# A change to a kernel

A Trainium2 kernel in raw Bass. Each change is traced through the code before it is run; then its result is given, and at the end why.

## The inputs

From the reference program:

~~~python
kernel_name = 'mk_conv_attn_hybrid_d4_conv_nhwc256_r4_a59cac'
~~~

The reference program's inputs, by name, type and shape:

~~~text
x: float32 [2, 16, 16, 64]
L0_conv_qkv_w: float32 [64, 192]
L0_conv_qkv_b: float32 [192]
L0_conv_rpb: float32 [8, 13, 13]
L0_conv_proj_w: float32 [64, 64]
L0_conv_proj_b: float32 [64]
L0_conv_g1_w: float32 [64, 16]
L0_conv_g1_b: float32 [16]
L0_conv_g2_w: float32 [16, 1]
L0_conv_g2_b: float32 [1]
L0_conv_ln_g: float32 [64]
L0_conv_ln_b: float32 [64]
L1_conv_gamma: float32 [64]
L1_conv_beta: float32 [64]
L1_conv_Wq: float32 [64, 64]
L1_conv_bq: float32 [64]
L1_conv_Wk: float32 [64, 64]
L1_conv_bk: float32 [64]
L1_conv_Wv: float32 [64, 64]
L1_conv_bv: float32 [64]
L1_conv_Wp: float32 [64, 64]
L1_conv_bp: float32 [64]
L2_attn_Wqkv: float32 [3, 64, 192]
L2_attn_Wproj: float32 [64, 64]
L2_attn_bproj: float32 [64]
L2_ffn_gate_w: float32 [64, 8]
L2_ffn_gate_b: float32 [8]
L2_ffn_W1: float32 [8, 64, 128]
L2_ffn_b1: float32 [8, 128]
L2_ffn_W2: float32 [8, 128, 64]
L2_ffn_b2: float32 [8, 64]
L3_attn_fc_w: float32 [64, 64]
L3_attn_fc_b: float32 [64]
L3_attn_score_w: float32 [64]
L3_ffn_U_i: float32 [64, 64]
L3_ffn_V_i: float32 [64, 64]
L3_ffn_b_i: float32 [64]
L3_ffn_U_f: float32 [64, 64]
L3_ffn_V_f: float32 [64, 64]
L3_ffn_b_f: float32 [64]
L3_ffn_U_c: float32 [64, 64]
L3_ffn_V_c: float32 [64, 64]
L3_ffn_b_c: float32 [64]
L3_ffn_U_o: float32 [64, 64]
L3_ffn_V_o: float32 [64, 64]
L3_ffn_b_o: float32 [64]
~~~

## The kernel

This version passes the check below. Parts that the changes do not touch are left out, as marked.

~~~python
from contextlib import ExitStack
import concourse.bass as bass
from concourse import mybir
F32 = mybir.dt.float32
BF16 = mybir.dt.bfloat16
F16 = mybir.dt.float16
U32 = mybir.dt.uint32
ALU = mybir.AluOpType
ACT = mybir.ActivationFunctionType
AX = mybir.AxisListType
P = 128
B, SIDE, C = 2, 16, 64
N = SIDE * SIDE
HALVES = N // P
HEADS, HD, K = 8, 8, 7
BAND = 11
KEYS = BAND * SIDE
KCH = KEYS // 2
KROW0 = (0, SIDE - BAND)
APAD, BPAD = 4, 9
AROWS, BCOLS = 2 * K - 1 + 2 * APAD, 2 * K - 1 + 2 * BPAD
E, HID = 8, 128
DIL = (1, 2, 3)
UP_FIRST = 5
PADT = 3
CHUNK = 8
STEPS_IN_BODY = 2 * CHUNK
HSCALE = 256.0
GATES = "gio"
CONST = dict(ident=P, centre=P, means=B, heads=HEADS)
BANDS = dict(band=HALVES * KEYS)
LATER = dict(group=P, eighths=B, dup0=P, diff=P, iota=E, onehot=E * P)
W0 = dict(q=P, k=P, v=P, g1=32, g2=P, proj0=C, proj1=C)
W1 = dict(q=P, k=P, v=P, p=P)
W2 = {f"{n}{d}": P for d in range(3) for n in "qkv"} | dict(proj=P)
W3 = dict(gate=E, b2=C, up=E * HID, down=E * C)
W4 = dict(fc=P, s0=P, s1=P)
W5 = {f"U{g}": P for g in GATES} | {f"V{g}": P for g in GATES} | {f"b{g}": P for g in GATES}
VEC = ["bq0", "bk0", "bv0_0", "bv0_1", "bp0", "g1b", "g2b", "lng", "lnb", "gamma", "beta", "bq1", "bk1", "bv1", "bp1",
       "bp2", "fcb"] + [f"b1_{e}" for e in range(E)]
VECS = {n: 1 for n in VEC} | dict(gateb=E)
def width(columns):
    return sum(columns.values())
def cols(tile, columns, name):
    at = 0
    for n, w in columns.items():
        if n == name:
            return tile[:, at:at + w]
        at += w
    raise KeyError(name)
def build(nc, x, const, bands, later, vec, positions, w0, w1, w2, w3, w4, w5, out):
    with ExitStack() as ctx:
        def sb(name, shape, dt=F32):
            return ctx.enter_context(nc.sbuf_tensor(name, shape, dt))
        semaphores = {}
        def on(name):
            if name not in semaphores:
                semaphores[name] = ctx.enter_context(nc.semaphore("s_" + name))
            return semaphores[name]
        bank = [ctx.enter_context(nc.psum_tensor(f"bank{i}", [P, 512], F32)) for i in range(8)]
        xtm = sb("xtm", [P, HALVES, B, C])
        cst, bnd, ltr = sb("cst", [P, width(CONST)]), sb("bnd", [P, width(BANDS)]), sb("ltr", [P, width(LATER)])
        vcs = sb("vcs", [P, width(VECS)])
        w0s, w1s, w2s = sb("w0s", [P, width(W0)]), sb("w1s", [P, width(W1)]), sb("w2s", [P, width(W2)])
        w3s, w4s, w5s = sb("w3s", [P, width(W3)]), sb("w4s", [P, width(W4)]), sb("w5s", [P, width(W5)])
        bias = sb("bias", [P, HALVES, HEADS, KEYS])
        def c(name):
            for tile, columns in ((cst, CONST), (bnd, BANDS), (ltr, LATER)):
                if name in columns:
                    return cols(tile, columns, name)
        def v(name):
            return cols(vcs, VECS, name)
        xf = sb("xf", [P, N])
        q0 = sb("q0", [P, B, N])
# ... lines 75 to 121 left out
        cwp = sb("cwp", [P, 4, 3, E], BF16)
        cr1, cr2 = sb("cr1", [P, 4, E]), sb("cr2", [P, 4, E])
        idb = sb("idb", [P, P], BF16)
        oneh = sb("oneh", [3 * E, E * P], BF16)
        cwt = sb("cwt", [3 * E, B * N], BF16)
        cwf = sb("cwf", [E, B * N])
        hg = sb("hg", [P, E, B * N])
        hw = sb("hw", [P, 3, B * N])
        t3 = sb("t3", [P, N])
        x4 = sb("x4", [P, N])
        qt4 = sb("qt4", [P, N])
        sdf = sb("sdf", [P, P])
        wsig = sb("wsig", [P, N])
        junk = sb("junk", [P, 16])
        cc = sb("cc", [P, N])
        cc2 = sb("cc2", [P, N])
        t4 = sb("t4", [P, N])
        x5 = sb("x5", [P, N + 3 * CHUNK])
        vparts, vlead = sb("vparts", [P, 3, 3, P], BF16), sb("vlead", [P, 3, P], F16)
        vsc, vr1, vr2 = (sb(n, [P, 3 * P]) for n in ("vsc", "vr1", "vr2"))
        ones = sb("ones", [P, CHUNK])
        gi, go, gos = sb("gi", [P, 1]), sb("go", [P, 2]), sb("gos", [P, 1])
        cell, hc = sb("cell", [P, 1]), sb("hc", [P, 1])
        ha, hb = sb("ha", [P, 1], F16), sb("hb", [P, 1], F16)
        hs = sb("hs", [P, N + STEPS_IN_BODY])
        ysum = sb("ysum", [P, N])
        ytm = sb("ytm", [P, HALVES, B, C])
        ident = c("ident")
        dif_bank, var_bank, rs_bank = ({n: bank[3 * (n == 5) + i] for n in range(1, 6)} for i in (0, 1, 2))
        up_bank, weight_bank = (bank[0], bank[1], bank[5]), (bank[2], bank[3], bank[6])
        v2_bank = (bank[6], bank[7], bank[0])
        UNITS = [(b, qt, pair) for qt in range(HALVES) for b in range(B) for pair in range(HEADS // 2)]
        NU = len(UNITS)
        gt, tc = bank[6][:, 0:1], bank[7][:, 0:1]
        block = ctx.enter_context(nc.Block())
        @block.sync
        def _(sp):
            for b in range(B):
                sp.dma_start(xtm[:, :, b], x[b].rearrange("(h p) c -> p h c", h=HALVES)).then_inc(on("x_in"), 16)
            sp.dma_start(cst[:], const).then_inc(on("const_in"), 16)
            sp.dma_start(bnd[:], bands).then_inc(on("bands_in"), 16)
            sp.dma_start(bias[:, 1], positions[:, 1]).then_inc(on("bias_in1"), 16)
            for w, name, dram in ((ltr, "later_in", later), (w1s, "w1_in", w1), (w2s, "w2_in", w2), (w3s, "w3_in", w3),
                                  (w5s, "w5_in", w5), (w4s, "w4_in", w4)):
                sp.dma_start(w[:], dram).then_inc(on(name), 16)
            for h in range(HALVES):
                sp.wait_ge(on("y_tm"), h + 1)
                sp.dma_start(out[:, h * P:(h + 1) * P, :].rearrange("b p c -> p b c"), ytm[:, h]).then_inc(on("out"), 16)
            sp.wait_ge(on("out"), 16 * HALVES)
        @block.gpsimd
        def _(pool):
            pool.memset(q0[:], 0.0).then_inc(on("q0_zero"), 1)
            pool.memset(vch[:], 0.0).then_inc(on("vch_zero"), 1)
            pool.memset(blank[:], 0.0).then_inc(on("blank_set"), 1)
            pool.memset(kp[:], 0.0).then_inc(on("kpad_zero"), 1)
            pool.memset(vp[:], 0.0).then_inc(on("vpad_zero"), 1)
            pool.memset(x5[:], 0.0).then_inc(on("x5_zero"), 1)
            pool.memset(x3[:], 0.0).then_inc(on("x3_zero"), 1)
            pool.memset(ones[:], 1.0).then_inc(on("ones_set"), 1)
            pool.memset(epsc[:, 0:1], 1e-5).then_inc(on("eps_set"), 1)
            pool.memset(epsc[:, 1:2], 1e-3).then_inc(on("eps_set"), 1)
            for qt in range(HALVES):
                pool.wait_ge(on("bias_in%d" % qt), 16)
                if qt == 0:
                    pool.wait_ge(on("bands_in"), 16)
                for h in range(HEADS):
                    pool.tensor_tensor(bias[:, qt, h], c("band")[:, qt * KEYS:(qt + 1) * KEYS], bias[:, qt, h],
                                       ALU.subtract).then_inc(on("bias_ready"), 1)
            pool.wait_ge(on("const_in"), 16)
            pool.tensor_copy(idb[:], ident).then_inc(on("idb_ready"), 1)
            pool.wait_ge(on("later_in"), 16)
            pool.tensor_copy(oneh[:], c("onehot")[0:3 * E]).then_inc(on("oneh_ready"), 1)
            pool.wait_ge(on("w5_in"), 16)
            vw = w5s[:, 3 * P:6 * P]
            flat = vparts[:].rearrange("p a g m -> p a (g m)")
            pool.tensor_scalar(vsc[:], vw, 1.0 / HSCALE, None, ALU.mult).then_inc(on("v_split"), 1)
            pool.wait_ge(on("v_split"), 1)
            pool.tensor_copy(vlead[:].rearrange("p g m -> p (g m)"), vsc[:]).then_inc(on("v_lead"), 1)
            pool.tensor_copy(flat[:, 0], vsc[:]).then_inc(on("v_split"), 1)
            pool.wait_ge(on("v_split"), 2)
            pool.tensor_tensor(vr1[:], vsc[:], flat[:, 0], ALU.subtract).then_inc(on("v_split"), 1)
            pool.wait_ge(on("v_split"), 3)
            pool.tensor_copy(flat[:, 1], vr1[:]).then_inc(on("v_split"), 1)
            pool.wait_ge(on("v_split"), 4)
            pool.tensor_tensor(vr2[:], vr1[:], flat[:, 1], ALU.subtract).then_inc(on("v_split"), 1)
            pool.wait_ge(on("v_split"), 5)
            pool.tensor_copy(flat[:, 2], vr2[:]).then_inc(on("v_parts"), 1)
        @block.scalar
        def _(act):
            asked = [0]
            def ask_table(function):
                asked[0] += 1
                act.activation(junk[:, asked[0]:asked[0] + 1], epsc[:, 0:1], function).then_inc(on("table"), 1)
            act.dma_start(w0s[:], w0).then_inc(on("w0_in"), 16)
            act.dma_start(vcs[:], vec).then_inc(on("vec_in"), 16)
            act.dma_start(bias[:, 0], positions[:, 0]).then_inc(on("bias_in0"), 16)
            act.wait_ge(on("g1_mm"), 1)
            act.wait_ge(on("vec_in"), 16)
            act.activation(g1[:], bank[3][0:32, 0:N], ACT.Relu, bias=v("g1b")[0:32]).then_inc(on("g1_ready"), 1)
            act.wait_ge(on("vch_zero"), 1)
            act.wait_ge(on("v0_mm"), 4)
            act.activation(vch[:, :, :, 0:HD].rearrange("p a h d -> p (a h) d"),
                           bank[2][0:KCH, :].rearrange("p (a d) -> p a d", d=HD), ACT.Copy).then_inc(on("vch"), 1)
            act.wait_ge(on("g2_mm"), 1)
            act.wait_ge(on("g2bh"), 1)
            act.activation(gateh[:], bank[7][:, 0:N], ACT.Tanh, bias=g2bh[:], scale=0.5).then_inc(on("gateh"), 1)
            def numerators(u):
                act.wait_ge(on("neg_max"), 2 * u + 2)
                if u >= 5:
                    act.wait_ge(on("p_turned"), u - 4)
                for h in range(2):
                    k = 2 * u + h
                    act.activation(pr[:, u % 5, h], sc[:, u % 4, h], ACT.Exp, bias=nmx[:, k:k + 1], scale=-1.0,
                                   accum_out=sums[:, k:k + 1]).then_inc(on("p_ready"), 1)
            def turned_copy(u):
                act.wait_ge(on("p_turned"), u + 1)
                if u >= 3:
                    act.wait_ge(on("pv_mm"), u - 2)
                act.activation(pt[:, u % 3].rearrange("p a c -> p (a c)"), bank[4 + u % 2][0:KCH, :], ACT.Copy)\
                   .then_inc(on("pt_ready"), 1)
# ... lines 242 to 246 left out
            act.wait_ge(on("pv_mm"), NU)
            act.activation(of[:, 1], bank[7][:], ACT.Identity, bias=v("bv0_1")).then_inc(on("of1"), 1)
            def root(n):
                ask_table(ACT.Sqrt)
                act.wait_ge(on("dif_mm"), n)
                act.activation(sq[:], dif_bank[n][:, 0:N], ACT.Square).then_inc(on("squares"), 1)
                act.wait_ge(on("var_mm"), n)
                act.wait_ge(on("eps_set"), 2)
                act.activation(sd[:].rearrange("p h b -> p (h b)"), var_bank[n][:, 0:HALVES * B], ACT.Sqrt,
                               bias=epsc[:, 0:1]).then_inc(on("root"), 1)
            root(1)
            act.wait_ge(on("gvar"), 1)
            act.activation(gtm[:, 2:3], gtm[:, 1:2], ACT.Sqrt, scale=-1.0, bias=epsc[:, 1:2]).then_inc(on("gsd"), 1)
            act.wait_ge(on("k1_mm"), 1)
            act.activation(k1[:], bank[1][:, 0:N], ACT.Identity, bias=v("bk1")).then_inc(on("k1"), 1)
            act.wait_ge(on("v1_mm"), 1)
            act.activation(v1[:].rearrange("p a c -> p (a c)"), bank[6][:, 0:N], ACT.Copy).then_inc(on("v1"), 1)
            for u in range(4):
                act.wait_ge(on("neg_max1"), u + 1)
                act.activation(p1[:, u], bank[2 + u][:, 0:N], ACT.Exp, bias=nm1[:, u:u + 1], scale=-1.0,
                               accum_out=sm1[:, u:u + 1]).then_inc(on("p1_ready"), 1)
            act.wait_ge(on("p1_turned"), 4)
# ... lines 269 to 281 left out
            root(3)
            act.wait_ge(on("lg2"), 1)
            act.activation(eg[:], lg2[:], ACT.Exp).then_inc(on("eg"), 1)
            for e in range(E):
                act.wait_ge(on("up_mm"), e + 1)
                act.activation(hg[:, e], up_bank[e % 3][:], ACT.Gelu, bias=v(f"b1_{e}")).then_inc(on("gelu"), 1)
            act.wait_ge(on("cw_turned"), 1)
            act.activation(cwf[:], bank[4][0:E, 0:B * N], ACT.Copy).then_inc(on("cwf"), 1)
            root(4)
            ask_table(ACT.Sigmoid)
            act.wait_ge(on("fc_mm"), 1)
            act.activation(qt4[:], bank[2][:, 0:N], ACT.Tanh, bias=v("fcb")).then_inc(on("qt4"), 1)
            act.wait_ge(on("score_mm"), 1)
            act.activation(wsig[:], bank[3][:, 0:N], ACT.Sigmoid).then_inc(on("wsig"), 1)
            root(5)
            ask_table(ACT.Sigmoid)
            with act.Fori(0, N, STEPS_IN_BODY) as base:
                for u in range(STEPS_IN_BODY):
                    t, pre, at = base + u, (u // CHUNK) * 3, u % CHUNK
                    act.wait_ge(on("i_pre"), t + 1)
                    act.activation(gi[:], bank[pre + 1][:, at:at + 1], ACT.Sigmoid)
                    act.wait_ge(on("g_pre"), t + 1)
                    act.activation(gt, bank[pre][:, at:at + 1], ACT.Tanh).then_inc(on("gates"), 1)
                    act.wait_ge(on("o_pre"), t + 1)
                    act.wait_ge(on("hc_ready"), t + 1)
                    act.activation(go[:, u % 2:u % 2 + 1], bank[pre + 2][:, at:at + 1], ACT.Sigmoid)\
                       .then_inc(on("o_gate"), 1)
                    act.wait_ge(on("gates"), t + 1)
                    act.activation(tc, gt, ACT.Tanh, scale=gi[:], bias=hc[:]).then_inc(on("tanh_c"), 1)
        @block.tensor
        def _(pe):
            mm = pe.matmul
            def keep_clock(free_bank, n):
                for _ in range(n):
                    mm(free_bank[:], blank[:, 0:P], blank[:], start=True, stop=True, skip_group_check=True)
            pe.wait_ge(on("x_in"), 16 * HALVES)
            pe.wait_ge(on("const_in"), 16)
            for h in range(HALVES):
                pe.transpose(bank[7][:, h * P:(h + 1) * P], xtm[:, h].rearrange("p b c -> p (b c)"), ident)\
                  .then_inc(on("x_turned"), 1)
            pe.wait_ge(on("w0_in"), 16)
            pe.wait_ge(on("xf"), 1)
            mm(bank[0][:, 0:N], cols(w0s, W0, "q"), xf[:], start=True, stop=True).then_inc(on("q0_mm"), 1)
            mm(bank[1][:, 0:N], cols(w0s, W0, "k"), xf[:], start=True, stop=True).then_inc(on("k0_mm"), 1)
            mm(bank[3][0:32, 0:N], cols(w0s, W0, "g1"), xf[:], start=True, stop=True).then_inc(on("g1_mm"), 1)
            for qt in range(HALVES):
                for ch in range(2):
                    at = KROW0[qt] * SIDE + ch * KCH
                    mm(bank[2][0:KCH, (2 * qt + ch) * P:(2 * qt + ch + 1) * P], xf[:, at:at + KCH],
                       cols(w0s, W0, "v"), start=True, stop=True).then_inc(on("v0_mm"), 1)
            def scores(u):
                b, qt, pair = UNITS[u]
                at = KROW0[qt] * SIDE
                if u >= 4:
                    pe.wait_ge(on("neg_max"), 2 * (u - 3))
                else:
                    pe.wait_ge(on("km"), 2 * pair + 2)
                if u == 2:
                    pe.wait_ge(on("vch"), 1)
                mm(bank[u % 4][:, 0:2 * KEYS], q0[:, b, qt * P:(qt + 1) * P],
                   km[:, 2 * pair:2 * pair + 2, at:at + KEYS], start=True, stop=True).then_inc(on("s_mm"), 1)
            def turn(u):
                pe.wait_ge(on("normalised"), u + 1)
                if u >= 2:
                    pe.wait_ge(on("pt_ready"), u - 1)
                for h in range(2):
                    for ch in range(2):
                        m = pe.transpose(bank[4 + u % 2][0:KCH, (2 * h + ch) * P:(2 * h + ch + 1) * P],
                                         pr[:, u % 5, h, ch * KCH:(ch + 1) * KCH], ident)
                m.then_inc(on("p_turned"), 1)
            def values(u):
                b, qt, pair = UNITS[u]
                pe.wait_ge(on("pt_ready"), u + 1)
                for h in range(2):
                    g, j = divmod(2 * pair + h, 4)
                    for ch in range(2):
                        m = mm(bank[6 + g][32 * j:32 * (j + 1), (b * HALVES + qt) * P:(b * HALVES + qt + 1) * P],
                               vch[:, 2 * qt + ch, b * HEADS + 2 * pair + h], pt[:, u % 3, 2 * h + ch],
                               start=(ch == 0), stop=(ch == 1))
                m.then_inc(on("pv_mm"), 1)
# ... lines 362 to 382 left out
            keep_clock(bank[4], 3)
            def b_part(parity, k):
                return mm(bank[3 * parity + k][:, 0:CHUNK], w5s[:, (6 + k) * P:(7 + k) * P], ones[:],
                          start=True, stop=False, skip_group_check=True)
            def norm(n, src):
                mm(dif_bank[n][:, 0:N], c("centre"), src, start=True, stop=True).then_inc(on("dif_mm"), 1)
                keep_clock(rs_bank[n], 2)
                if n < 5:
                    keep_clock(rs_bank[n], 1)
                else:
                    b_part(0, 0)
                pe.wait_ge(on("squares"), n)
                for h in range(HALVES):
                    m = mm(var_bank[n][:, h * B:(h + 1) * B], sq[:, h * P:(h + 1) * P], c("means"), start=True, stop=True)
                m.then_inc(on("var_mm"), 1)
                if n == 5:
                    b_part(0, 1)
                    b_part(0, 2)
                keep_clock(rs_bank[n], 3)
                pe.wait_ge(on("rs"), n)
                for h in range(HALVES):
                    m = pe.transpose(rs_bank[n][:, h * P:(h + 1) * P], rsw[:, h].rearrange("p b c -> p (b c)"), ident)
                m.then_inc(on("rs_mm"), 1)
                keep_clock(var_bank[n], 2)
# ... lines 407 to 490 left out
            def up(e):
                if e >= 3:
                    pe.wait_ge(on("gelu"), e - 2)
                mm(up_bank[e % 3][:], cols(w3s, W3, "up")[:, e * HID:(e + 1) * HID], x3[:].rearrange("p b n -> p (b n)"),
                   start=True, stop=True).then_inc(on("up_mm"), 1)
            def spread_weight(e):
                if e >= 3:
                    pe.wait_ge(on("weighted"), e - 2)
                mm(weight_bank[e % 3][:], oneh[:, e * P:(e + 1) * P], cwt[:], start=True, stop=True).then_inc(on("cw_mm"), 1)
            def down(e):
                pe.wait_ge(on("weighted"), e + 1)
                for b in range(B):
                    m = mm(bank[7][b * C:(b + 1) * C, 0:N], cols(w3s, W3, "down")[:, e * C:(e + 1) * C],
                           hw[:, e % 3, b * N:(b + 1) * N], start=(e == 0), stop=False, skip_group_check=True)
                m.then_inc(on("down_mm"), 1)
            for e in range(UP_FIRST):
# ... lines 507 to 510 left out
            for h in range(HALVES):
                for b in range(B):
                    u, at = h * B + b, b * N + h * P
                    pe.transpose(cwb[0:3 * E, at:at + P], cwp[:, u].rearrange("p a e -> p (a e)"), idb[:])
                    m = pe.transpose(bank[4][0:E, at:at + P], cw[:, u], ident)
            m.then_inc(on("cw_turned"), 1)
            up(UP_FIRST)
# ... lines 518 to 524 left out
                    up(e + UP_FIRST + 1)
                if e >= 1:
                    down(e - 1)
            pe.wait_ge(on("cwf"), 1)
            for b in range(B):
                mm(bank[7][b * C:(b + 1) * C, 0:N], cols(w3s, W3, "b2")[0:E], cwf[:, b * N:(b + 1) * N],
                   start=False, stop=False, skip_group_check=True)
            down(E - 1)
            pe.wait_ge(on("t3"), 1)
            norm(4, t3[:])
            pe.wait_ge(on("w4_in"), 16)
            pe.wait_ge(on("x4"), 1)
            mm(bank[2][:, 0:N], cols(w4s, W4, "fc"), x4[:], start=True, stop=True).then_inc(on("fc_mm"), 1)
            mm(bank[4][:, 0:N], c("dup0"), x4[:], start=True, stop=True)
            mm(bank[5][:, 0:N], c("diff"), x4[:], start=True, stop=True).then_inc(on("dup_mm"), 1)
            pe.wait_ge(on("sdf"), 1)
            pe.wait_ge(on("qt4"), 1)
            mm(bank[3][:, 0:N], sdf[:], qt4[:], start=True, stop=True).then_inc(on("score_mm"), 1)
            keep_clock(bank[7], 4)
            pe.wait_ge(on("w5_in"), 16)
            pe.wait_ge(on("ones_set"), 1)
            pe.wait_ge(on("t4"), 1)
            norm(5, t4[:])
            def x_part(parity, k, start):
                return mm(bank[3 * parity + k][:, 0:CHUNK], w5s[:, k * P:(k + 1) * P], x5[:, bass.ds(start, CHUNK)],
                          start=False, stop=False, skip_group_check=True)
            def recur(parity, k, at, parts, h):
                for weight in parts:
                    m = mm(bank[3 * parity + k][:, at:at + 1], weight, h, start=False, stop=False, skip_group_check=True)
                return m
            pe.wait_ge(on("v_parts"), 1)
            pe.wait_ge(on("v_lead"), 1)
            pe.wait_ge(on("x5"), 1)
            for k in (1, 0, 2):
                x_part(0, k, 0)
            with pe.Fori(0, N, STEPS_IN_BODY) as base:
                for u in range(STEPS_IN_BODY):
                    t, parity, at = base + u, u // CHUNK, u % CHUNK
                    pe.wait_ge(on("ha_ready"), t + 1)
                    for k in (1, 0, 2):
                        recur(parity, k, at, [vparts[:, a, k] for a in range(3)], ha[:])
                    pe.wait_ge(on("hb_ready"), t + 1)
                    recur(parity, 1, at, [vlead[:, 1]], hb[:]).then_inc(on("i_pre"), 1)
                    recur(parity, 0, at, [vlead[:, 0]], hb[:]).then_inc(on("g_pre"), 1)
                    recur(parity, 2, at, [vlead[:, 2]], hb[:]).then_inc(on("o_pre"), 1)
                    if at < 3:
                        b_part(1 - parity, at)
                    elif at < 6:
                        x_part(1 - parity, at - 3, base + (parity + 1) * CHUNK)
            pe.wait_ge(on("ysum"), 1)
            for h in range(HALVES):
                pe.transpose(bank[h][:, 0:P], ysum[:, h * P:(h + 1) * P], ident).then_inc(on("y_turned"), 1)
        @block.vector
        def _(dve):
            tt, ts, stt = dve.tensor_tensor, dve.tensor_scalar, dve.scalar_tensor_tensor
            links = [0]
            def link(ins):
                links[0] += 1
                ins.then_inc(on("dve_link"), 1)
                dve.wait_ge(on("dve_link"), links[0])
            dve.wait_ge(on("x_turned"), HALVES)
            dve.tensor_copy(xf[:], bank[7][:, 0:N]).then_inc(on("xf"), 1)
            dve.wait_ge(on("vec_in"), 16)
            ts(g2bh[:], v("g2b"), 0.5, None, ALU.mult).then_inc(on("g2bh"), 1)
            dve.wait_ge(on("q0_mm"), 1)
            dve.wait_ge(on("q0_zero"), 1)
            for b in range(B):
                r = slice(b * C, (b + 1) * C)
                ts(q0[r, b], bank[0][r, 0:N], v("bq0")[r], -(HD ** -0.5), ALU.add, ALU.mult).then_inc(on("q0"), 1)
            dve.wait_ge(on("k0_mm"), 1)
            link(ts(k0[:], bank[1][:, 0:N], v("bk0"), None, ALU.add))
            for h in range(HEADS):
                ts(km[:, h], k0[:], c("heads")[:, h:h + 1], None, ALU.mult).then_inc(on("km"), 1)
            def row_min(u):
                b, qt, pair = UNITS[u]
                dve.wait_ge(on("s_mm"), u + 1)
                dve.wait_ge(on("bias_ready"), qt * HEADS + 2 * pair + 2)
                if u >= 4:
                    dve.wait_ge(on("p_ready"), 2 * (u - 3))
                for h in range(2):
                    k = 2 * u + h
                    dve.tensor_tensor_reduce(sc[:, u % 4, h], bank[u % 4][:, h * KEYS:(h + 1) * KEYS],
                                             bias[:, qt, 2 * pair + h], 1.0, 3.0e38, ALU.add, ALU.min,
                                             nmx[:, k:k + 1]).then_inc(on("neg_max"), 1)
            def normalise(u):
                k = 2 * u
                dve.wait_ge(on("p_ready"), k + 2)
                link(dve.reciprocal(rsum[:, k:k + 2], sums[:, k:k + 2]))
                for h in range(2):
                    m = ts(pr[:, u % 5, h], pr[:, u % 5, h], rsum[:, k + h:k + h + 1], None, ALU.mult)
                m.then_inc(on("normalised"), 1)
            for u in range(NU + 1):
# ... lines 617 to 620 left out
            dve.wait_ge(on("gateh"), 1)
            ts(gate[:], gateh[:], 0.5, 0.5, ALU.mult, ALU.add).then_inc(on("gate"), 1)
            dve.wait_ge(on("pv_mm"), NU - 2)
            ts(of[:, 0], bank[6][:], v("bv0_0"), None, ALU.add).then_inc(on("of0"), 1)
            dve.wait_ge(on("proj0_mm"), 1)
            dve.wait_ge(on("gate"), 1)
            link(stt(out=pg[:], in0=bank[1][:, 0:N], scalar=v("bp0"), in1=gate[:], op0=ALU.add, op1=ALU.mult))
            tt(y0[:], pg[:], xf[:], ALU.add).then_inc(on("y0"), 1)
            def norm(n, dst, done):
                dve.wait_ge(on("squares"), n)
                dve.tensor_copy(dif[:], dif_bank[n][:, 0:N]).then_inc(on("dif"), 1)
                dve.wait_ge(on("root"), n)
                link(dve.reciprocal(rs[:], sd[:]))
                dve.tensor_copy(rsw[:], rs[:][:, :, :, None].broadcast_to([P, HALVES, B, C])).then_inc(on("rs"), 1)
                dve.wait_ge(on("rs_mm"), n)
                dve.wait_ge(on("dif"), n)
                if n == 3:
                    dve.wait_ge(on("x3_zero"), 1)
                    for b in range(B):
                        r = slice(b * C, (b + 1) * C)
                        tt(dst[r, b], dif[r, :], rs_bank[n][r, 0:N], ALU.mult).then_inc(on(done), 1)
                else:
                    tt(dst, dif[:], rs_bank[n][:, 0:N], ALU.mult).then_inc(on(done), 1)
            norm(1, lno[:], "lno")
            dve.wait_ge(on("lno"), 1)
            ts(t0[:], lno[:], v("lng"), v("lnb"), ALU.mult, ALU.add).then_inc(on("t0"), 1)
            dve.wait_ge(on("t0"), 1)
            link(dve.bn_stats(st6[:], t0[:]))
# ... lines 649 to 659 left out
            link(ts(lno[:], t0[:], gtm[:, 6:7], gtm[:, 4:5], ALU.subtract, ALU.mult))
            ts(xn[:], lno[:], v("beta"), None, ALU.add).then_inc(on("xn"), 1)
            dve.wait_ge(on("q1_mm"), 1)
            ts(q1[:], bank[0][:, 0:N], v("bq1"), -(C ** -0.5), ALU.add, ALU.mult).then_inc(on("q1"), 1)
            for u in range(4):
                dve.wait_ge(on("s1_mm"), u + 1)
                dve.tensor_reduce(nm1[:, u:u + 1], bank[2 + u][:, 0:N], AX.X, ALU.min).then_inc(on("neg_max1"), 1)
            for u in range(5):
# ... lines 668 to 670 left out
                if u >= 1:
                    dve.wait_ge(on("rm1"), u)
                    ts(pn1[:, u - 1], p1[:, u - 1], rm1[:, u - 1:u], None, ALU.mult).then_inc(on("pn1"), 1)
            dve.wait_ge(on("p1_turned"), 2)
            dve.tensor_copy(pt1[:, 0].rearrange("p a c -> p (a c)"), bank[7][:]).then_inc(on("pt1_0"), 1)
            dve.wait_ge(on("o1_mm"), 1)
            ts(o1[:], bank[1][:, 0:N], v("bv1"), None, ALU.add).then_inc(on("o1"), 1)
            dve.wait_ge(on("proj1_mm"), 1)
            stt(out=t1[:], in0=bank[2][:, 0:N], scalar=v("bp1"), in1=xn[:], op0=ALU.add, op1=ALU.add)\
                .then_inc(on("t1"), 1)
            norm(2, x2[:], "x2")
            for d in range(3):
                dve.wait_ge(on("k2_ready"), d + 1)
                dve.wait_ge(on("qkv2_mm"), 2 * d + 2)
                for j in range(3):
                    s = PADT + (j - 1) * DIL[d]
                    tt(qk[:, d, j], bank[3 + d][:, 0:N], kp[:, d, s:s + N], ALU.mult).then_inc(on("qk"), 1)
            logits = bank[1][:, 0:9 * HALVES * B].rearrange("p (d j x) -> p d j x", d=3, j=3)
            dve.wait_ge(on("logit_mm"), 1)
# ... lines 690 to 704 left out
            def weighted_value(n):
                d, j = divmod(n, 3)
                s = PADT + (j - 1) * DIL[d]
                dve.wait_ge(on("w_turned"), n + 1)
                dve.wait_ge(on("v2_ready"), d + 1)
                tt(wv[:, d, j], bank[2 + n % 4][:, 0:N], vp[:, d, s:s + N], ALU.mult).then_inc(on("wv"), 1)
            def sum_two(d):
                dve.wait_ge(on("wv"), 3 * d + 2)
                tt(wa[:, d], wv[:, d, 0], wv[:, d, 1], ALU.add).then_inc(on("wa"), 1)
            for n in range(9):
                weighted_value(n)
                if n % 3 == 2:
                    sum_two(n // 3)
            dve.wait_ge(on("proj2_mm"), 1)
            stt(out=t2[:], in0=bank[6][:, 0:N], scalar=v("bp2"), in1=t1[:], op0=ALU.add, op1=ALU.add)\
                .then_inc(on("t2"), 1)
            norm(3, x3[:], "x3")
            dve.wait_ge(on("gate_mm"), 1)
            link(tt(lg[:], bank[2][:, 0:4 * E].rearrange("p (u e) -> p u e", e=E),
               v("gateb")[:, None, :].broadcast_to([P, 4, E]), ALU.add))
            link(dve.tensor_reduce(mg[:], lg[:], AX.X, ALU.max))
            tt(lg2[:], lg[:], mg[:][:, :, None].broadcast_to([P, 4, E]), ALU.subtract).then_inc(on("lg2"), 1)
            dve.wait_ge(on("eg"), 1)
            link(dve.tensor_reduce(sg[:], eg[:], AX.X, ALU.add))
            link(dve.reciprocal(rg[:], sg[:]))
            link(tt(pg3[:], eg[:], rg[:][:, :, None].broadcast_to([P, 4, E]), ALU.mult))
            for u in range(4):
                dve.max(top[:, u], pg3[:, u]).then_inc(on("top"), 1)
# ... lines 733 to 737 left out
            for k, dst in ((0, ca), (1, cb)):
                tt(dst[:], c("iota")[:, None, :].broadcast_to([P, 4, E]), topf[:, :, k:k + 1].broadcast_to([P, 4, E]),
                   ALU.is_equal).then_inc(on("picked"), 1)
            for k, dst in ((0, ca), (1, cb)):
                dve.wait_ge(on("picked"), k + 1)
                m = tt(dst[:], dst[:], top[:, :, k:k + 1].broadcast_to([P, 4, E]), ALU.mult)
            link(m)
            link(tt(cw[:], ca[:], cb[:], ALU.add))
            dve.tensor_copy(cwp[:, :, 0], cw[:]).then_inc(on("cw_parts"), 1)
            dve.wait_ge(on("cw_parts"), 1)
            link(tt(cr1[:], cw[:], cwp[:, :, 0], ALU.subtract))
            dve.tensor_copy(cwp[:, :, 1], cr1[:]).then_inc(on("cw_parts"), 1)
            dve.wait_ge(on("cw_parts"), 2)
            link(tt(cr2[:], cr1[:], cwp[:, :, 1], ALU.subtract))
            dve.tensor_copy(cwp[:, :, 2], cr2[:]).then_inc(on("cw_parts"), 1)
            dve.wait_ge(on("cw_turned"), 1)
            dve.tensor_copy(cwt[:], bank[3][:].bitcast(BF16)[0:3 * E, 0:B * N]).then_inc(on("cwt"), 1)
            for e in range(E):
                dve.wait_ge(on("gelu"), e + 1)
                dve.wait_ge(on("cw_mm"), e + 1)
                if e >= 3:
                    dve.wait_ge(on("down_mm"), e - 2)
                tt(hw[:, e % 3], hg[:, e], weight_bank[e % 3][:], ALU.mult).then_inc(on("weighted"), 1)
            dve.wait_ge(on("down_mm"), E)
            tt(t3[:], bank[7][:, 0:N], t2[:], ALU.add).then_inc(on("t3"), 1)
            norm(4, x4[:], "x4")
            dve.wait_ge(on("w4_in"), 16)
            tt(sdf[:], cols(w4s, W4, "s1"), cols(w4s, W4, "s0"), ALU.subtract).then_inc(on("sdf"), 1)
            dve.wait_ge(on("dup_mm"), 1)
            tt(cc2[:], bank[4][:, 0:N], t3[:], ALU.add).then_inc(on("cc"), 1)
            dve.wait_ge(on("wsig"), 1)
            tt(cc[:], bank[5][:, 0:N], wsig[:], ALU.mult).then_inc(on("cc"), 1)
            dve.wait_ge(on("cc"), 2)
            tt(t4[:], cc[:], cc2[:], ALU.add).then_inc(on("t4"), 1)
            dve.memset(hc[:], 0.0).then_inc(on("hc_ready"), 1)
            dve.memset(ha[:], 0.0).then_inc(on("ha_ready"), 1)
            dve.memset(hb[:], 0.0).then_inc(on("hb_ready"), 1)
            dve.wait_ge(on("x5_zero"), 1)
            norm(5, x5[:, 0:N], "x5")
            with dve.Fori(0, N, STEPS_IN_BODY) as base:
                for u in range(STEPS_IN_BODY):
                    t, o = base + u, go[:, u % 2:u % 2 + 1]
                    dve.wait_ge(on("o_gate"), t + 1)
                    ts(gos[:], o, HSCALE, None, ALU.mult)
                    dve.wait_ge(on("tanh_c"), t + 1)
                    stt(out=ha[:], in0=tc, scalar=HSCALE, in1=o, op0=ALU.mult, op1=ALU.mult).then_inc(on("ha_ready"), 1)
                    stt(out=cell[:], in0=gt, scalar=gi[:], in1=hc[:], op0=ALU.mult, op1=ALU.add)
                    dve.wait_ge(on("ha_ready"), t + 2)
                    stt(out=hb[:], in0=tc, scalar=gos[:], in1=ha[:], op0=ALU.mult, op1=ALU.subtract)\
                        .then_inc(on("hb_ready"), 1)
                    tt(hs[:, bass.ds(t, 1)], tc, o, ALU.mult).then_inc(on("h_ready"), 1)
                    dve.wait_ge(on("h_ready"), t + 1)
                    tt(hc[:], hs[:, bass.ds(t, 1)], cell[:], ALU.mult).then_inc(on("hc_ready"), 1)
            dve.wait_ge(on("h_ready"), N)
            tt(ysum[:], hs[:, 0:N], t4[:], ALU.add).then_inc(on("ysum"), 1)
            for h in range(HALVES):
                dve.wait_ge(on("y_turned"), h + 1)
                dve.tensor_copy(ytm[:, h].rearrange("p b c -> p (b c)"), bank[h][:, 0:P]).then_inc(on("y_tm"), 1)
def constants(np):
    f = np.float32
    out = {}
    out["ident"] = np.eye(P, dtype=f)
    batch = np.arange(P) // C
    same = (batch[:, None] == batch[None, :]).astype(f)
    out["centre"] = np.eye(P, dtype=f) - same / C
    out["means"] = (batch[:, None] == np.arange(B)[None, :]).astype(f) / C
    groups = np.arange(P) // (C // 8)
    out["group"] = (groups[:, None] == groups[None, :]).astype(f) / (C // 8)
    out["eighths"] = (batch[:, None] == np.arange(B)[None, :]).astype(f) * C ** -0.5
    src, dst = np.arange(P)[:, None], np.arange(P)[None, :]
    out["dup0"] = ((src < C) & (dst % C == src)).astype(f)
    out["diff"] = (dst >= C) * ((src == dst).astype(f) - (src == dst - C).astype(f))
    out["heads"] = ((np.arange(P) % C) // HD)[:, None] == np.arange(HEADS)[None, :]
    out["iota"] = np.tile(np.arange(E), (P, 1))
    start = np.clip(np.arange(SIDE) - K // 2, 0, SIDE - K)
    inside = (np.arange(SIDE)[None, :] >= start[:, None]) & (np.arange(SIDE)[None, :] < start[:, None] + K)
    band = np.zeros((2, 8, SIDE, BAND, SIDE), bool)
    for qt in range(2):
        rows = inside[8 * qt:8 * qt + 8, KROW0[qt]:KROW0[qt] + BAND]
        band[qt] = rows[:, None, :, None] & inside[None, :, None, :]
    band = np.where(band, 0.0, 1e30).reshape(2, P, KEYS)
    out["band"] = band.transpose(1, 0, 2).reshape(P, 2 * KEYS)
# ... lines 820 to 822 left out
    out["onehot"] = one.reshape(P, E * P)
    return [np.concatenate([out[n].astype(f).reshape(P, w) for n, w in columns.items()], axis=1)
            for columns in (CONST, BANDS, LATER)]
def kernel(**inputs):
    import numpy as np
    import concourse.bacc as bacc
    from concourse.bass_utils import run_bass_kernel_spmd as run
    a = {n: np.asarray(x) for n, x in inputs.items()}
    def blocks(w):
        k, m = w.shape
        out = np.zeros((2 * k, 2 * m), w.dtype)
        out[:k, :m] = w
        out[k:, m:] = w
        return out
    def rows(w):
        return np.concatenate([w, np.zeros((P - w.shape[0], w.shape[1]), w.dtype)])
    def both(x):
        return rows(np.tile(x.reshape(-1, 1), (2, 1)))
    def spread(x):
        x = x.reshape(4, HD, -1)
        return np.pad(x, ((0, 0), (0, 32 - HD), (0, 0))).reshape(P, -1)
    def pack(columns, parts):
        return np.ascontiguousarray(np.concatenate([parts[n] for n in columns], axis=1))
    L0 = {n[8:]: x for n, x in a.items() if n.startswith("L0_conv_")}
# ... lines 847 to 849 left out
    s = np.tile(a["L3_attn_score_w"].reshape(C, 1), (1, C))
    qkv = L0["qkv_w"]
    wqkv = a["L2_attn_Wqkv"]
    parts = {
        "w0": pack(W0, dict(q=blocks(qkv[:, :C]), k=blocks(qkv[:, C:2 * C]), v=blocks(qkv[:, 2 * C:]),
                            g1=blocks(L0["g1_w"]), g2=rows(blocks(np.tile(L0["g2_w"], (1, C)))),
# ... lines 856 to 859 left out
        "w3": pack(W3, dict(gate=np.tile(a["L2_ffn_gate_w"], (2, 1)), b2=rows(a["L2_ffn_b2"]),
                            up=np.tile(a["L2_ffn_W1"].transpose(1, 0, 2).reshape(C, E * HID), (2, 1)),
# ... lines 862 to 866 left out
    parts["w5"] = pack(W5, {f"U{g}": blocks(F3[f"U_{n}"]) for g, n in lstm.items()}
                       | {f"V{g}": blocks(F3[f"V_{n}"]) for g, n in lstm.items()}
                       | {f"b{g}": rows(np.tile(F3[f"b_{n}"].reshape(1, C), (1, 2))) for g, n in lstm.items()})
# ... lines 870 to 875 left out
    vec["gateb"] = np.tile(a["L2_ffn_gate_b"].reshape(1, E), (P, 1))
# ... lines 877 to 887 left out
    args = [nc.dram_tensor(f"in_{n}", parts[n].shape, mybir.dt.from_np(parts[n].dtype), kind="ExternalInput").ap()
            for n in order]
    args.append(nc.dram_tensor("out_y", (B, N, C), F32, kind="ExternalOutput").ap())
# ... lines 891 to 894 left out
~~~

## The check

Each version is built for the chip and then run in the instruction-level simulator with its race detector on. The run must end, and the outputs must be finite and agree with the reference within bounds. A version can fail by a data race, a semaphore race, a deadlock, NaN or inf, wrong values, a read of memory that it has not written, or a refusal by the build. The simulator fills memory that was never written with NaN and refuses most reads of bytes that still belong to an earlier tile.

## Change 1, to the kernel above

~~~diff
--- before.py
+++ after.py
@@ -26,6 +26,9 @@
 CHUNK = 8
 STEPS_IN_BODY = 2 * CHUNK
 HSCALE = 256.0
+VSCALE = 16.0
+PRE = HSCALE * VSCALE
+GRID = 8192.0
 GATES = "gio"
 CONST = dict(ident=P, centre=P, means=B, heads=HEADS)
 BANDS = dict(band=HALVES * KEYS)
@@ -137,10 +140,11 @@
         cc2 = sb("cc2", [P, N])
         t4 = sb("t4", [P, N])
         x5 = sb("x5", [P, N + 3 * CHUNK])
-        vparts, vlead = sb("vparts", [P, 3, 3, P], BF16), sb("vlead", [P, 3, P], F16)
-        vsc, vr1, vr2 = (sb(n, [P, 3 * P]) for n in ("vsc", "vr1", "vr2"))
+        vparts = sb("vparts", [P, 2, 3, P], F16)
+        vsc, vrest = sb("vsc", [P, 3 * P]), sb("vrest", [P, 3 * P])
         ones = sb("ones", [P, CHUNK])
-        gi, go, gos = sb("gi", [P, 1]), sb("go", [P, 2]), sb("gos", [P, 1])
+        gi, go = sb("gi", [P, 2]), sb("go", [P, 2, 4])
+        terms_a, terms_b = sb("terms_a", [P, 2, 3]), sb("terms_b", [P, 2, 4])
         cell, hc = sb("cell", [P, 1]), sb("hc", [P, 1])
         ha, hb = sb("ha", [P, 1], F16), sb("hb", [P, 1], F16)
         hs = sb("hs", [P, N + STEPS_IN_BODY])
@@ -152,7 +156,8 @@
         v2_bank = (bank[6], bank[7], bank[0])
         UNITS = [(b, qt, pair) for qt in range(HALVES) for b in range(B) for pair in range(HEADS // 2)]
         NU = len(UNITS)
-        gt, tc = bank[6][:, 0:1], bank[7][:, 0:1]
+        gt, tq = bank[6][:, 0:2], bank[7][:, 0:4]
+        tc, tc_ends = tq[:, 0:1], tq[:, 0:4:3]
         block = ctx.enter_context(nc.Block())
         @block.sync
         def _(sp):
@@ -194,18 +199,15 @@
             pool.wait_ge(on("w5_in"), 16)
             vw = w5s[:, 3 * P:6 * P]
             flat = vparts[:].rearrange("p a g m -> p a (g m)")
-            pool.tensor_scalar(vsc[:], vw, 1.0 / HSCALE, None, ALU.mult).then_inc(on("v_split"), 1)
+            for part in (slice(0, 3 * P), slice(6 * P, 9 * P)):
+                pool.tensor_scalar(w5s[:, part], w5s[:, part], PRE, None, ALU.mult).then_inc(on("ub_scaled"), 1)
+            pool.tensor_scalar(vsc[:], vw, VSCALE, None, ALU.mult).then_inc(on("v_split"), 1)
             pool.wait_ge(on("v_split"), 1)
-            pool.tensor_copy(vlead[:].rearrange("p g m -> p (g m)"), vsc[:]).then_inc(on("v_lead"), 1)
             pool.tensor_copy(flat[:, 0], vsc[:]).then_inc(on("v_split"), 1)
             pool.wait_ge(on("v_split"), 2)
-            pool.tensor_tensor(vr1[:], vsc[:], flat[:, 0], ALU.subtract).then_inc(on("v_split"), 1)
+            pool.tensor_tensor(vrest[:], vsc[:], flat[:, 0], ALU.subtract).then_inc(on("v_split"), 1)
             pool.wait_ge(on("v_split"), 3)
-            pool.tensor_copy(flat[:, 1], vr1[:]).then_inc(on("v_split"), 1)
-            pool.wait_ge(on("v_split"), 4)
-            pool.tensor_tensor(vr2[:], vr1[:], flat[:, 1], ALU.subtract).then_inc(on("v_split"), 1)
-            pool.wait_ge(on("v_split"), 5)
-            pool.tensor_copy(flat[:, 2], vr2[:]).then_inc(on("v_parts"), 1)
+            pool.tensor_copy(flat[:, 1], vrest[:]).then_inc(on("v_parts"), 1)
         @block.scalar
         def _(act):
             asked = [0]
@@ -297,17 +299,19 @@
             ask_table(ACT.Sigmoid)
             with act.Fori(0, N, STEPS_IN_BODY) as base:
                 for u in range(STEPS_IN_BODY):
-                    t, pre, at = base + u, (u // CHUNK) * 3, u % CHUNK
+                    t, pre, at, two = base + u, (u // CHUNK) * 3, u % CHUNK, u % 2
                     act.wait_ge(on("i_pre"), t + 1)
-                    act.activation(gi[:], bank[pre + 1][:, at:at + 1], ACT.Sigmoid)
+                    act.activation(gi[:, two:two + 1], bank[pre + 1][:, at:at + 1], ACT.Sigmoid, scale=1.0 / PRE)
                     act.wait_ge(on("g_pre"), t + 1)
-                    act.activation(gt, bank[pre][:, at:at + 1], ACT.Tanh).then_inc(on("gates"), 1)
+                    act.activation(gt[:, two:two + 1], bank[pre][:, at:at + 1], ACT.Tanh, scale=1.0 / PRE)\
+                       .then_inc(on("gates"), 1)
                     act.wait_ge(on("o_pre"), t + 1)
+                    act.activation(go[:, two, 0:3], bank[pre + 2][:, at:at + 1].broadcast_to([P, 3]), ACT.Sigmoid,
+                                   scale=1.0 / PRE).then_inc(on("o_gate"), 1)
+                    act.wait_ge(on("gates"), t + 1)
                     act.wait_ge(on("hc_ready"), t + 1)
-                    act.activation(go[:, u % 2:u % 2 + 1], bank[pre + 2][:, at:at + 1], ACT.Sigmoid)\
-                       .then_inc(on("o_gate"), 1)
-                    act.wait_ge(on("gates"), t + 1)
-                    act.activation(tc, gt, ACT.Tanh, scale=gi[:], bias=hc[:]).then_inc(on("tanh_c"), 1)
+                    act.activation(tc_ends, gt[:, two:two + 1].broadcast_to([P, 2]), ACT.Tanh, scale=gi[:, two:two + 1],
+                                   bias=hc[:]).then_inc(on("tanh_c"), 1)
         @block.tensor
         def _(pe):
             mm = pe.matmul
@@ -541,19 +545,17 @@
             pe.wait_ge(on("qt4"), 1)
             mm(bank[3][:, 0:N], sdf[:], qt4[:], start=True, stop=True).then_inc(on("score_mm"), 1)
             keep_clock(bank[7], 4)
-            pe.wait_ge(on("w5_in"), 16)
+            pe.wait_ge(on("ub_scaled"), 2)
             pe.wait_ge(on("ones_set"), 1)
             pe.wait_ge(on("t4"), 1)
             norm(5, t4[:])
             def x_part(parity, k, start):
                 return mm(bank[3 * parity + k][:, 0:CHUNK], w5s[:, k * P:(k + 1) * P], x5[:, bass.ds(start, CHUNK)],
                           start=False, stop=False, skip_group_check=True)
-            def recur(parity, k, at, parts, h):
-                for weight in parts:
-                    m = mm(bank[3 * parity + k][:, at:at + 1], weight, h, start=False, stop=False, skip_group_check=True)
-                return m
+            def recur(parity, k, at, part, h):
+                return mm(bank[3 * parity + k][:, at:at + 1], vparts[:, part, k], h, start=False, stop=False,
+                          skip_group_check=True)
             pe.wait_ge(on("v_parts"), 1)
-            pe.wait_ge(on("v_lead"), 1)
             pe.wait_ge(on("x5"), 1)
             for k in (1, 0, 2):
                 x_part(0, k, 0)
@@ -561,12 +563,14 @@
                 for u in range(STEPS_IN_BODY):
                     t, parity, at = base + u, u // CHUNK, u % CHUNK
                     pe.wait_ge(on("ha_ready"), t + 1)
-                    for k in (1, 0, 2):
-                        recur(parity, k, at, [vparts[:, a, k] for a in range(3)], ha[:])
+                    for part in range(2):
+                        recur(parity, 1, at, part, ha[:])
                     pe.wait_ge(on("hb_ready"), t + 1)
-                    recur(parity, 1, at, [vlead[:, 1]], hb[:]).then_inc(on("i_pre"), 1)
-                    recur(parity, 0, at, [vlead[:, 0]], hb[:]).then_inc(on("g_pre"), 1)
-                    recur(parity, 2, at, [vlead[:, 2]], hb[:]).then_inc(on("o_pre"), 1)
+                    recur(parity, 1, at, 0, hb[:]).then_inc(on("i_pre"), 1)
+                    for k, name in ((0, "g_pre"), (2, "o_pre")):
+                        for part in range(2):
+                            recur(parity, k, at, part, ha[:])
+                        recur(parity, k, at, 0, hb[:]).then_inc(on(name), 1)
                     if at < 3:
                         b_part(1 - parity, at)
                     elif at < 6:
@@ -774,17 +778,21 @@
             dve.memset(hb[:], 0.0).then_inc(on("hb_ready"), 1)
             dve.wait_ge(on("x5_zero"), 1)
             norm(5, x5[:, 0:N], "x5")
+            dve.memset(tq[:, 1:2], GRID)
+            dve.memset(tq[:, 2:3], -GRID)
             with dve.Fori(0, N, STEPS_IN_BODY) as base:
                 for u in range(STEPS_IN_BODY):
-                    t, o = base + u, go[:, u % 2:u % 2 + 1]
+                    t, two = base + u, u % 2
+                    o = go[:, two, 0:1]
                     dve.wait_ge(on("o_gate"), t + 1)
-                    ts(gos[:], o, HSCALE, None, ALU.mult)
+                    ts(go[:, two, 3:4], o, -1.0, None, ALU.mult).then_inc(on("minus_o"), 1)
                     dve.wait_ge(on("tanh_c"), t + 1)
-                    stt(out=ha[:], in0=tc, scalar=HSCALE, in1=o, op0=ALU.mult, op1=ALU.mult).then_inc(on("ha_ready"), 1)
-                    stt(out=cell[:], in0=gt, scalar=gi[:], in1=hc[:], op0=ALU.mult, op1=ALU.add)
-                    dve.wait_ge(on("ha_ready"), t + 2)
-                    stt(out=hb[:], in0=tc, scalar=gos[:], in1=ha[:], op0=ALU.mult, op1=ALU.subtract)\
-                        .then_inc(on("hb_ready"), 1)
+                    dve.tensor_tensor_reduce(terms_a[:, two], tq[:, 0:3], go[:, two, 0:3], HSCALE, 0.0,
+                                             ALU.mult, ALU.add, ha[:]).then_inc(on("ha_ready"), 1)
+                    dve.wait_ge(on("minus_o"), t + 1)
+                    dve.tensor_tensor_reduce(terms_b[:, two], tq, go[:, two], -HSCALE, 0.0,
+                                             ALU.mult, ALU.add, hb[:]).then_inc(on("hb_ready"), 1)
+                    stt(out=cell[:], in0=gt[:, two:two + 1], scalar=gi[:, two:two + 1], in1=hc[:], op0=ALU.mult, op1=ALU.add)
                     tt(hs[:, bass.ds(t, 1)], tc, o, ALU.mult).then_inc(on("h_ready"), 1)
                     dve.wait_ge(on("h_ready"), t + 1)
                     tt(hc[:], hs[:, bass.ds(t, 1)], cell[:], ALU.mult).then_inc(on("hc_ready"), 1)
~~~

### Trace

1. The diff, hunk by hunk.
 - Constants: `VSCALE = 16`, `PRE = 4096`, `GRID = 8192`.
 - Tiles: `vparts` becomes two F16 parts; `vlead`, `vr1`, `vr2`, `gos` go; `gi` is [P,2], `go` is [P,2,4]; `terms_a`, `terms_b` are new.
 - PSUM names: `gt` is bank 6 columns 0:2, `tq` is bank 7 columns 0:4, `tc` is column 0, `tc_ends` is columns 0 and 3.
 - Pool: U and b in `w5s` are scaled in place (`ub_scaled`); V is split in two; `v_lead` goes.
 - ScalarE loop: slot `two`, scale `1/PRE`, a three-wide `go`, a two-wide tanh.
 - TensorE: waits on `ub_scaled`; the `g` and `o` matmuls on `ha` move after `i_pre`.
 - VectorE: two memsets into `tq`; `ha` and `hb` come from `tensor_tensor_reduce`; `cell` moves behind `hb`; `minus_o` is new.

2. Weights. W5 is 9 blocks of 128: U at 0:3P, V at 3P:6P, b at 6P:9P. The slices `(0, 3P)` and `(6P, 9P)` miss V, so `vsc = 16 V` reads untouched bytes. TensorE waits for `ub_scaled` 2 before `norm(5, ...)`, whose `b_part` is the first reader; Pool had waited for `w5_in`. Split steps wait for `v_split` 1, 2, 3, each with its increment. `v_parts` covers both parts because part 0 was already waited through `v_split` 3. Closed. No removed `v_lead` wait remains.

3. Arithmetic. U and b carry 4096, and V·16 times h·256 also carries 4096; `scale=1.0 / PRE` removes it. For `ha` the products are 256·tc·o, +2^21·o and -2^21·o. Added in fp32 in order, the sum is 256·tc·o rounded to a step of at most 1/8, which F16 holds below 256. For `hb` the four terms give round(256·tc·o) - 256·tc·o with the sign flipped, the remainder. The old call `1.0, 3.0e38, ALU.add, ALU.min` fixes the argument order as scale, then initial value. The values look sound if the adds run in fp32 in that order.

4. Operand legality. Each reduce reads one PSUM tensor (`tq`) and one SBUF tensor (`go`), within the Trainium skill's limit of one PSUM tensor input (PSUM page). The PSUM writes are F32. The reduced outputs `ha` and `hb` are F16. Whether the builder objects to a narrow accumulator is not shown by any printed line; this stays an open risk.

5. TensorE loop, t = 0. It waits for `ha_ready` 1 (memset), runs `i` parts 0 and 1 on `ha`, waits for `hb_ready` 1, then increments `i_pre`, `g_pre`, `o_pre`. Could `ha` be overwritten before the `g` and `o` matmuls read it? The VectorE write of `ha` waits for `tanh_c` 1, which ScalarE issues after `o_pre` 1, the last matmul. Closed for t = 7 and 15 too. The `i`, `g`, `o` banks differ, so ScalarE reading bank `pre+1` does not meet TensorE writing bank `pre`.

6. Slots. `gi[two]` at t+2 is written behind the tanh of t+1, which waited for `hc_ready` t+2; that follows `cell` of t. `go[two]` is covered the same way. Column 3 of `go` is written with `minus_o`, waited at t+1 before `hb`. At t = 255 the targets are 256, matching 256 increments. No semaphore has a second producer.

7. `cell` moved. Old order: `cell` before `hb`, so `hb_ready` followed its read of `gt`. New order: `hb` increments `hb_ready` t+2, then `cell` reads `gt[:, two]`. Meanwhile TensorE, released by `hb_ready`, produces `g_pre` t+2 and ScalarE writes `gt` of the other column. Does anything order the two? `hc_ready` is waited only after that write. Bytes differ, but both columns are in bank 6 on the same partitions. The PSUM page says that accesses of two engines to one bank and quadrant collide even at disjoint columns. No semaphore closes this pair; only timing separates it.

8. The memsets. `dve.memset(tq[:, 1:2], GRID)` and `dve.memset(tq[:, 2:3], -GRID)` carry no increment. The first reader is the `ha` reduce at t = 0 on `tq[:, 0:3]`. VectorE instructions in between: the `minus_o` scalar op. Waits in between: `o_gate` 1 and `tanh_c` 1, both from ScalarE.

9. Can those waits imply that the memsets finished? `tanh_c` 1 rests on `gates`, `o_pre` 1 and `hc_ready` 1. `hc_ready` 1 is from a memset before `norm(5)`. `o_pre` 1 rests on `ha_ready` 1, `hb_ready` 1 and `x5`; `x5` is incremented by the last op of `norm(5)`, which stands before the two memsets. `minus_o`, issued after them, is waited only after the `ha` reduce. So no chain contains the memsets' completion.

10. Is program order enough? The Trainium skill, on VectorE, says that a same-engine read-after-write is not made safe by the drain; a semaphore or one intervening op removed the measured staleness. Here one op intervenes, so silicon may well read 8192, but there is no recorded order. The old loop always got one: `gos` was read after `ha_ready` t+2, `cell` after `h_ready` t+1. The first `ha` reduce lacks such a wait.

11. The same memsets against ScalarE: the first `tc_ends` write goes to bank 7 and waits for nothing after `x5`, so it is unordered with two VectorE writes to bank 7 as well, disjoint columns, same quadrants. From t = 1 on, `hc_ready` 2 follows all `tq` reads of t = 0, so later trips close.

12. Ranking. The memset of `tq` against the reduce at t = 0 and against the first `tc_ends` write comes first. The `gt` bank 6 pair between `cell` of t and the tanh of t+1 follows. Both are accesses with no ordering edge, on every schedule, though time usually separates them. The F16 reduction output is a lesser chance of refusal. The forecast is a data race; passing remains possible if the detector accepts queue order on VectorE and compares bytes rather than banks.

Verdict before the run: it fails with a data race (chance of passing: 29 in 100).

### Result

The version was refused by the build.

~~~text
ValueError: Not accumulating in float32! This might be a precision bug. Fix or silence `with nc.allow_low_precision(reason=...):`
  line 899, in kernel: build(nc, *args)
  line 581, in build: @block.vector
  line 790, in _: dve.tensor_tensor_reduce(terms_a[:, two], tq[:, 0:3], go[:, two, 0:3], HSCALE, 0.0,
~~~

## Trying a fix

Step 4 left this open. The message stops at the first `tensor_tensor_reduce`, whose accumulator `ha[:]` is F16; `hb[:]` in the second has the same slip. Both sums need F32 accumulators, then ordered conversions into the F16 matmul operands.

~~~diff
--- before.py
+++ after.py
@@ -148,4 +148,5 @@
         cell, hc = sb("cell", [P, 1]), sb("hc", [P, 1])
         ha, hb = sb("ha", [P, 1], F16), sb("hb", [P, 1], F16)
+        ha_sum, hb_sum = sb("ha_sum", [P, 1]), sb("hb_sum", [P, 1])
         hs = sb("hs", [P, N + STEPS_IN_BODY])
         ysum = sb("ysum", [P, N])
@@ -789,9 +790,13 @@
                     dve.wait_ge(on("tanh_c"), t + 1)
                     dve.tensor_tensor_reduce(terms_a[:, two], tq[:, 0:3], go[:, two, 0:3], HSCALE, 0.0,
-                                             ALU.mult, ALU.add, ha[:]).then_inc(on("ha_ready"), 1)
+                                             ALU.mult, ALU.add, ha_sum[:]).then_inc(on("ha_summed"), 1)
                     dve.wait_ge(on("minus_o"), t + 1)
                     dve.tensor_tensor_reduce(terms_b[:, two], tq, go[:, two], -HSCALE, 0.0,
-                                             ALU.mult, ALU.add, hb[:]).then_inc(on("hb_ready"), 1)
+                                             ALU.mult, ALU.add, hb_sum[:]).then_inc(on("hb_summed"), 1)
                     stt(out=cell[:], in0=gt[:, two:two + 1], scalar=gi[:, two:two + 1], in1=hc[:], op0=ALU.mult, op1=ALU.add)
+                    dve.wait_ge(on("ha_summed"), t + 1)
+                    dve.tensor_copy(ha[:], ha_sum[:]).then_inc(on("ha_ready"), 1)
+                    dve.wait_ge(on("hb_summed"), t + 1)
+                    dve.tensor_copy(hb[:], hb_sum[:]).then_inc(on("hb_ready"), 1)
                     tt(hs[:, bass.ds(t, 1)], tc, o, ALU.mult).then_inc(on("h_ready"), 1)
                     dve.wait_ge(on("h_ready"), t + 1)
~~~

Both accumulators are now F32, and each copy waits for its sum, so the refusal should go. The counts of `ha_ready` and `hb_ready` stay unchanged, and `hb_ready` now follows the `cell` read of `gt`. Two scalars and two semaphores are added. The two `tq` memsets still lack an increment, so a race at t = 0 is the likelier outcome; the order and precision of the reduction are a lesser risk. Chance of passing: 30 in 100.

The patched version failed with a data race.

~~~text
PsumBankConflict: PSUM bank conflict (core 0): Activation WRITE(bank7) and the earlier DVE WRITE(bank7) both use PSUM bank 7, partitions 0-31, and nothing orders them: the earlier instruction is DVE instruction #253 and engine Activation is only synchronized with DVE instructions through #251. Two engines may not access one 2048-byte PSUM bank within the same 32-partition quadrant at the same time, reads included and whether or not their bytes overlap (here partitions 0-127 on DVE and 0-127 on Activation): the bank is one single-ported RAM per partition and the hardware does not arbitrate. On trn2 the NEFF runs to completion and NRT reports TRAINIUM_NC_ERROR_TYPE_PSUM_COLLISION (NRT_EXEC_COMPLETED_WITH_ERR, code 1004), a colliding read can return corrupted data and a colliding Activation or DVE write is mostly dropped; measured for every pairing of a PE write, an Activation read or write and a DVE read or write in one block, clean across quadrants and across banks. Order the two with a semaphore wait, or put them on different banks. (neuron-cc's scheduler fences such pairs, in a pass
~~~

### A second try, on top of the first

The refusal is gone; the race it hid now shows. The message names bank 7, written by DVE instruction #253 and then by Activation, which is synchronized only through #251. The code fits: `norm(5, x5[:, 0:N], "x5")` ends with the increment of `x5`, and the two memsets of `tq[:, 1:2]` and `tq[:, 2:3]` come next with none. At t = 0 ScalarE reaches its `tc_ends` write through `x5`, `o_pre`, `gates` and an `hc_ready` raised before `norm(5)`, so nothing carries the memsets' completion. Change 1 added both memsets. The first `tensor_tensor_reduce` reads `tq[:, 0:3]` with the same gap on VectorE. A repair needs a count that covers both memsets, awaited on both engines. Moving them before `norm(5)` would meet `keep_clock(bank[7], 4)` instead.

~~~diff
--- before.py
+++ after.py
@@ -299,4 +299,5 @@
             root(5)
             ask_table(ACT.Sigmoid)
+            act.wait_ge(on("grid_set"), 2)
             with act.Fori(0, N, STEPS_IN_BODY) as base:
                 for u in range(STEPS_IN_BODY):
@@ -780,6 +781,7 @@
             dve.wait_ge(on("x5_zero"), 1)
             norm(5, x5[:, 0:N], "x5")
-            dve.memset(tq[:, 1:2], GRID)
-            dve.memset(tq[:, 2:3], -GRID)
+            dve.memset(tq[:, 1:2], GRID).then_inc(on("grid_set"), 1)
+            dve.memset(tq[:, 2:3], -GRID).then_inc(on("grid_set"), 1)
+            dve.wait_ge(on("grid_set"), 2)
             with dve.Fori(0, N, STEPS_IN_BODY) as base:
                 for u in range(STEPS_IN_BODY):
~~~

Both engines now wait for `grid_set` 2 before their loops, so the first `tc_ends` write and the first reduce follow both memsets. VectorE raises the count without needing anything from ScalarE's loop, so no deadlock arises. Later writes to bank 7 wait for `hc_ready`, and the `gt` read by `cell` precedes `hb_ready`. What remains is arithmetic: whether the reduce adds in F32 in order, leaving the remainder for `hb`. Chance of passing: 77 in 100.

The patched version passed the check.

The run confirms that both conversions and the `grid_set` waits pass together; it was not made on a chip. The patch cures both faults, but `ha_ready` now follows both reduces and `cell`, giving up the early release of the matmuls on `ha`. "Both sums need F32 accumulators" is too strict: the message also allows `nc.allow_low_precision`. The second try's "awaited on both engines" is too strict as well: with the wait on ScalarE alone, `tanh_c` 1 follows `grid_set` 2, and VectorE waits for `tanh_c` 1 before its first reduce. No run tested alone whether step 7's bank 6 pair needed the order that `hb_ready` now gives.

## Why change 1 failed

The deciding rule comes from the builder's refusal: a `tensor_tensor_reduce` that sums with `ALU.add` accumulates into a float32 output unless a stated permission surrounds it. Before the change both F16 tiles were the plain `out=` of `stt`, an elementwise write, so no accumulator was involved.

The second fault falls under the PSUM page of the Trainium skill: two engines need an order on one bank and quadrant, even at disjoint columns. The old VectorE loop wrote nothing to that bank; ScalarE alone wrote `tc` there, behind `hc_ready`.

On a chip. The build refuses this version, so no program exists and nothing reaches a chip.

The trace in hindsight. Step 4 stopped short. It noticed that "The reduced outputs `ha` and `hb` are F16", then left the matter "an open risk" because no printed line showed a builder objection. That was true, since the rule itself appears only in the message, but the F16 declaration, the `ALU.add` reduction and the absence of any permission around the new calls were all printed.

Step 12 then called this "a lesser chance" and put the races first, although a refusal at build comes before any race can be detected.

Step 3's "step of at most 1/8" is slightly too strict: the large term is 2^21·o, so the step varies with `o` and can reach 1/4 when the sum passes 2^21.

Steps 9 and 11 hold: the run of the first try reported the unordered writes of bank 7. The same missing completion before the first reduce, named in step 10, was mended with them and not reported by itself. Step 7's pair was never run as the change left it, because the first try already placed the increment of `hb_ready` behind `cell`.

To carry over. Where a sum is reduced into a tile narrower than float32, as when a reduction replaces an elementwise write into an F16 tile, check the dtype of the reduced output and whether `nc.allow_low_precision` surrounds the call. Rank that build check ahead of any race, and keep the race on the list: a refusal hides it until the build succeeds.
